# A change to a kernel

A Trainium2 kernel in raw Bass for eight cores. Each change is traced through the code before it is run; then its result is given, and at the end why.

## The inputs

From the reference program:

~~~python
kernel_name = 'mk_seq_postln_d1_jaxref_2048_3a6ed0'
~~~

The reference program's inputs, by name, type and shape, before any split over the cores:

~~~text
L0_attn_x: float32 [4, 2048, 2048]
L0_attn_Wq: float32 [2048, 2048]
L0_attn_Wk: float32 [2048, 2048]
L0_attn_Wv: float32 [2048, 2048]
L0_attn_Wo: float32 [2048, 2048]
L0_ffn_shared_w1: float32 [2, 2048, 1408]
L0_ffn_shared_b1: float32 [2, 1408]
L0_ffn_shared_w2: float32 [2, 1408, 2048]
L0_ffn_shared_b2: float32 [2, 2048]
L0_ffn_routed_w1: float32 [16, 2048, 1408]
L0_ffn_routed_b1: float32 [16, 1408]
L0_ffn_routed_w2: float32 [16, 1408, 2048]
L0_ffn_routed_b2: float32 [16, 2048]
L0_ffn_centroids: float32 [16, 2048]
L0_ffn_bias: float32 [16]
~~~

## The kernel

This version passes the check below. Parts that the changes do not touch are left out, as marked.

~~~python
import contextlib
import numpy as np
import ml_dtypes
import concourse.bass as bass
import concourse.mybir as mybir
from concourse.bass_utils import run_bass_kernel_spmd
F32 = mybir.dt.float32
BF16 = mybir.dt.bfloat16
I32 = mybir.dt.int32
U32 = mybir.dt.uint32
AF = mybir.ActivationFunctionType
ALU = mybir.AluOpType
AX = mybir.AxisListType
D = 2048
S = 2048
T = 1024
NT = 8
NH = 16
DH = 128
NF = 1408
FCH = 11
NR = 16
NE = 18
KR = 4
CAP = 320
LCAP = 384
INV = 0.08838834764831845
EPS = 1e-5
NEG = -1.0e30
EMPTY = 20000.0
NSLOT = 9
PRE_ATTN = 6
ENGINES = ("sync", "gpsimd", "tensor", "vector", "scalar")
SHARED = [(s, fc) for s in range(2) for fc in range(FCH)]
GROUPS = [SHARED[0:4], SHARED[4:8], SHARED[8:10], SHARED[10:12], SHARED[12:14],
          SHARED[14:16], SHARED[16:18], SHARED[18:22]]
FILL_AT = {0: 72, 3: 128, 5: 128, 7: 128, 9: 128, 11: 128}
TURN_AT = {(0, 4): 0, (0, 9): 1, (1, 4): 5}
PRE_EXPERTS = (0, 2, 4, 6, 8, 10, 12)
def pre_units():
    units = [("w1", s, fc) for s, fc in GROUPS[1]] + [("w2", s, fc) for s, fc in GROUPS[1]]
    for e in PRE_EXPERTS:
        units += [("w1", 2 + e, u) for u in range(FCH)] + [("w2", 2 + e, u) for u in range(FCH)]
    return units
PRE_UNITS = pre_units()
PRE_INDEX = {u: i for i, u in enumerate(PRE_UNITS)}
class SB:
    DMA_POOLS = {
# ... lines 49 to 54 left out
    def __init__(self):
        self.ops = {e: [] for e in ENGINES}
        self.cnt = {}
        self.pool_pos = {k: 0 for k in self.DMA_POOLS}
        self.emitted_wait = {}
    def branch_off(self):
        child = SB()
        child.cnt = dict(self.cnt)
        child.pool_pos = dict(self.pool_pos)
        child.emitted_wait = dict(self.emitted_wait)
        return child
    def dma(self, eng, fn, pool=None):
        pool = pool or eng
        sems = self.DMA_POOLS[pool]
        sem = sems[self.pool_pos[pool] % len(sems)]
        self.pool_pos[pool] += 1
        self.wait(eng, sem)
        self.do(eng, fn, sem, 16)
        return (sem, self.cnt[sem])
    def dma_total_marks(self, pool):
        return [(s, self.cnt.get(s, 0)) for s in self.DMA_POOLS[pool]]
    def wait_all(self, eng, marks):
        for s, v in marks:
            self.wait(eng, s, v)
    def do(self, eng, fn, sem=None, n=1):
        if sem is not None:
            self.cnt[sem] = self.cnt.get(sem, 0) + n
        self.ops[eng].append(("op", fn, sem, n))
    def wait(self, eng, sem, val=None):
        v = self.cnt.get(sem, 0) if val is None else val
        if v > 0 and self.emitted_wait.get((eng, sem), 0) < v:
            self.emitted_wait[(eng, sem)] = v
            self.ops[eng].append(("wait", sem, v))
    def mark(self, sem):
        return self.cnt.get(sem, 0)
    def vec(self, fn):
        self.do("vector", fn, "dv", 1)
        return ("dv", self.cnt["dv"])
    def vchain(self, fn):
        self.wait("vector", "dv")
        return self.vec(fn)
    def act(self, fn):
        self.do("scalar", fn, "ac", 1)
        return ("ac", self.cnt["ac"])
    def mm(self, fn, last):
        self.do("tensor", fn, "pe" if last else None, 1)
        return ("pe", self.cnt.get("pe", 0))
def kcount(i):
    return 256 * (i + 1)
def build_nc():
    nc = bass.Bass("TRN2", target_bir_lowering=False)
    xT = nc.dram_tensor("xT", [4 * 128, 16 * 512], F32, kind="ExternalInput").ap()
    xo = nc.dram_tensor("xo", [128, NT * D], F32, kind="ExternalInput").ap()
    wqkv = nc.dram_tensor("wqkv", [8 * 128, 3 * 4096], F32, kind="ExternalInput").ap()
    wo = nc.dram_tensor("wo", [128, 16 * D], F32, kind="ExternalInput").ap()
    w1x = nc.dram_tensor("w1x", [NE * 128, FCH * D], F32, kind="ExternalInput").ap()
    w2x = nc.dram_tensor("w2x", [NE * 128, FCH * D], F32, kind="ExternalInput").ap()
    b1x = nc.dram_tensor("b1x", [128, NE * FCH], F32, kind="ExternalInput").ap()
    b2x = nc.dram_tensor("b2x", [NE, D], F32, kind="ExternalInput").ap()
    cen = nc.dram_tensor("cen", [128, 16 * 16], F32, kind="ExternalInput").ap()
    m256 = nc.dram_tensor("m256", [128, 256], F32, kind="ExternalInput").ap()
    cbx = nc.dram_tensor("cbx", [128, 768], BF16, kind="ExternalInput").ap()
    cfx = nc.dram_tensor("cfx", [128, 192], F32, kind="ExternalInput").ap()
    out = nc.dram_tensor("out", [T, D], F32, kind="ExternalOutput").ap()
    u_scr = nc.dram_tensor("u_scr", [T, D], BF16).ap()
    y_scr = nc.dram_tensor("y_scr", [T * KR, D], F32).ap()
    list_scr = nc.dram_tensor("list_scr", [NR * LCAP, 1], F32).ap()
    wpre = nc.dram_tensor("wpre", [len(PRE_UNITS) * 128, D], BF16).ap()
    y_half = y_scr.rearrange("t (q c) -> (t q) c", q=2)
    y_quart = y_scr.rearrange("t (q c) -> (t q) c", q=4)
    ACOLS = 102400
    est = contextlib.ExitStack()
    def small(name, cols, dt):
        return est.enter_context(nc.sbuf_tensor(name, [128, cols], dt))
    ar = small("ar", ACOLS, BF16)
    cb_sb = small("cb_sb", 768, BF16)
    cf_sb = small("cf_sb", 192, F32)
    mask_sb = small("mask_sb", 256, BF16)
    cen_sb = small("cen_sb", 256, BF16)
    b1_sb = small("b1_sb", NE * FCH, F32)
    st_sb = small("st_sb", 16, F32)
    ln_sb = small("ln_sb", 64, F32)
    fill_sb = small("fill_sb", 48, F32)
    z_sb = small("z_sb", 128, F32)
    gk_sb = small("gk_sb", 32, F32)
    dest_sb = small("dest_sb", 32, U32)
    gidx_sb = small("gidx_sb", 48, U32)
    sidx_sb = small("sidx_sb", 96, U32)
    flag_sb = small("flag_sb", 8, I32)
    PP = est.enter_context(nc.psum_tensor("PP", [128, 4096], F32))
    ident_sb = cb_sb[:, 0:128]
    tri_sb = cb_sb[:, 128:256]
    ones_sb = cb_sb[:, 256:384]
    lower_sb = cb_sb[:, 384:640]
    zero_sb = cb_sb[:, 640:768]
    identf_sb = cf_sb[:, 0:128]
    ebase_sb = cf_sb[:, 128:144]
    bias_sb = cf_sb[:, 144:160]
    rid_sb = cf_sb[:, 160:192]
    negmx_sp = [st_sb[:, i:i + 1] for i in range(3)]
    lsum_sp = [st_sb[:, 3 + i:4 + i] for i in range(3)]
    linv_sp = [st_sb[:, 6 + i:7 + i] for i in range(3)]
    def carve(off, cols, dt=BF16):
        assert off + cols <= ACOLS
        v = ar[:, off:off + cols]
        return v.bitcast(dt) if dt != BF16 else v
    def psum_bank(b):
        return PP[:, b * 512:(b + 1) * 512]
    x_bf = carve(0, 32768)
# ... lines 164 to 181 left out
    G_bf = carve(80896, 1024)[0:NE, :]
    y_in = carve(98304, 4096, F32)
    def Hr(fc):
        return carve(29696 + fc * CAP, CAP) if fc < 9 else carve(79872 + (fc - 9) * CAP, CAP)
    big = [carve(69632, 2048), carve(71680, 2048)]
    tmp = [carve(73728 + 256 * i, 256, F32) for i in range(12)]
    sel_bf = carve(76800, 128)
    g_sb = carve(77056, 256, F32)
    def emit(plans):
        sb = SB()
        pre_mark = {}
        def precast(n):
            for unit in PRE_UNITS[len(pre_mark):len(pre_mark) + n]:
                kind, ge, u = unit
                k = PRE_INDEX[unit]
                src = w1x if kind == "w1" else w2x
                pre_mark[unit] = sb.dma("gpsimd", (lambda e, k=k, ge=ge, u=u, src=src: e.dma_start(
                    out=wpre[k * 128:(k + 1) * 128, :],
                    in_=src[ge * 128:(ge + 1) * 128, u * 2048:(u + 1) * 2048])), pool="pre")
# ... lines 201 to 204 left out
            sb.dma("gpsimd", lambda e: e.dma_start(out=cen_sb[:, :], in_=cen)),
            sb.dma("gpsimd", lambda e: e.dma_start(out=mask_sb[:, :], in_=m256)),
        ]
        sb.vec(lambda e: e.memset(fill_sb[:, :], EMPTY))
        sb.wait("sync", "dv")
        fill_mark = sb.dma("sync", lambda e: e.dma_start(out=list_scr.rearrange("(p j) c -> p (j c)", p=128),
                                                         in_=fill_sb[:, :]))
        def load_w(kind, g):
            c0 = "qkv".index(kind) * 4096
            return sb.dma("gpsimd", lambda e: e.dma_start(
                out=w_at[kind][:, :], in_=wqkv[g * 128:(g + 1) * 128, c0:c0 + 4096]))
        def load_x(c, hf):
            return sb.dma("gpsimd", lambda e: e.dma_start(
                out=x_bf[:, c * 8192 + hf * 4096: c * 8192 + (hf + 1) * 4096],
                in_=xT[c * 128:(c + 1) * 128, hf * 4096:(hf + 1) * 4096]))
# ... lines 220 to 231 left out
        BK_P = (4, 5)
        BK_T, BK_V = 6, 7
# ... lines 234 to 330 left out
        def next_w(kind, g):
            if g < 8:
                sb.wait("gpsimd", "pe", w_done[kind])
                w_ready[kind, g] = load_w(kind, g)
                precast(PRE_ATTN)
        for _ in proj_group(0):
            pass
        for kind in "qkv":
# ... lines 339 to 346 left out
        def fill(n):
            nonlocal fill_debt, fill_gen
            fill_debt += n
            while fill_debt > 0 and fill_gen is not None:
                got = next(fill_gen, None)
                if got is None:
                    fill_gen = None
                    break
                fill_debt -= got
            if fill_gen is None:
                fill_debt = 0.0
# ... lines 358 to 442 left out
        FILL_A, FILL_B, FILL_D = 3, 4, 4
# ... lines 444 to 477 left out
        for dn in range(4):
            wo_marks.append(sb.dma("gpsimd", (lambda e, dn=dn: e.dma_start(
                out=wo_sb[:, dn * 8192:(dn + 1) * 8192], in_=wo[:, dn * 8192:(dn + 1) * 8192]))))
        precast(len(PRE_UNITS))
        attn_pe = sb.mark("pe")
        attn_dv = sb.mark("dv")
        attn_ac = sb.mark("ac")
        order = [4, 5, 6, 0, 1, 2, 3, 7]
        xtm_ready = {}
        for ti in order:
            sb.wait("sync", "pe", proj_pe if ti in (4, 5, 6) else attn_pe)
            if ti not in (4, 5, 6):
                sb.wait("sync", "dv", attn_dv)
                sb.wait("sync", "ac", attn_ac)
            xtm_ready[ti] = sb.dma("sync", (lambda e, ti=ti: e.dma_start(
                out=x_tm[ti], in_=xo[:, ti * 2048:(ti + 1) * 2048])))
# ... lines 494 to 498 left out
        tp_free = {6: ("ac", attn_ac), 7: ("ac", ctx_evac_ac)}
        xhat_ready = {}
        gate_done = {}
        def ln_stats(ti, chunk):
            st = ln_sb[:, (ti % 2) * 32:(ti % 2) * 32 + 24]
            return sb.vchain(lambda e: e.bn_stats(st[:, chunk * 6:(chunk + 1) * 6],
                                                  x_tm[ti][:, chunk * 512:(chunk + 1) * 512]))
# ... lines 506 to 551 left out
        u_stored = []
        x2_ready = []
        def u_transpose(n, ti):
            par = n % 2
            sb.wait("tensor", *u_ready[ti])
            for half in range(2):
                bank = 6 + half
                sb.wait("tensor", *tp_free[bank])
                tb = psum_bank(bank).bitcast(BF16)
                for b in range(8):
                    dc = half * 8 + b
                    m = sb.mm((lambda e, b=b, dc=dc, tb=tb: e.transpose(
                        tb[:, b * 128:(b + 1) * 128], u_bf[par][:, dc * 128:(dc + 1) * 128], ident_sb)), b == 7)
                if half == 1:
                    u_freed[par] = u_freed[par] + [m]
                sb.wait("vector", *m)
                tp_free[bank] = sb.vec((lambda e, half=half, tb=tb: e.tensor_copy(
                    xhat3[:, half * 8:(half + 1) * 8, ti * 128:(ti + 1) * 128],
                    tb.rearrange("p (b t) -> p b t", b=8))))
            xhat_ready[ti] = tp_free[7]
        def gate_scores(ti):
            sb.wait("tensor", *xhat_ready[ti])
            for dc in range(16):
                m = sb.mm((lambda e, dc=dc: e.matmul(
                    PP[:, 5 * 512 + ti * 16: 5 * 512 + (ti + 1) * 16],
                    xhat[:, dc * 1024 + ti * 128: dc * 1024 + (ti + 1) * 128],
                    cen_sb[:, dc * 16:(dc + 1) * 16],
                    start=(dc == 0), stop=(dc == 15), skip_group_check=True)), dc == 15)
            gate_done[ti] = m
        sb.wait("tensor", "dv", attn_dv)
        for n, ti in enumerate(order):
# ... lines 583 to 589 left out
        ring = {"free": [], "plan": [], "at": {}, "load": {}, "used": [], "spare": None}
# ... lines 591 to 610 left out
        def pump():
            while ring["plan"] and ring["free"]:
                unit = ring["plan"].pop(0)
                slot, mark = ring["free"].pop(0)
                ring["at"][unit] = slot
                ring["load"][unit] = load_unit(unit, slot, mark)
            if not ring["plan"] and ring["spare"] is not None:
                ring["spare"] += ring["free"]
                ring["free"] = []
        def use(unit):
            if unit not in ring["used"]:
                ring["used"].append(unit)
            if plans is None:
                return ring_sb[0]
            sb.wait("tensor", *ring["load"][unit])
            return ring_sb[ring["at"][unit]]
        def release(unit, mark):
            if plans is None:
                return
            ring["free"].append((ring["at"].pop(unit), mark))
            pump()
        def set_plan(units):
            ring["plan"] = list(units)
            ring["used"] = []
            pump()
        rb = {}
        def take_bank():
            bank = next(iter(rb))
            sb.wait_all("tensor", rb.pop(bank))
            return bank
        def give_bank(bank, mark):
            rb[bank] = [mark]
        hs_free = [None]
        def w2_kind(ge):
            return "w2" if ge < 2 else "w2d"
        def dense_group(fcs, gate=None, bias2=False, after_tile=None, nt_outer=False):
            h_ready = {}
            pairs = [(j, nt) for j in range(len(fcs)) for nt in range(2)]
            if nt_outer:
                pairs = [(j, nt) for nt in range(2) for j in range(len(fcs))]
            for j, nt in pairs:
                ge, fc = fcs[j]
                bank = None
                for dc in range(16):
                    yield 1
                    if bank is None:
                        w = use(("w1", ge, fc))
                        bank = take_bank()
                        for ti in range(4 * nt, 4 * nt + 4):
                            sb.wait("tensor", *xhat_ready[ti])
                    m = sb.mm((lambda e, dc=dc, w=w, bank=bank, nt=nt: e.matmul(
                        psum_bank(bank), w[:, dc * 128:(dc + 1) * 128],
                        xhat[:, dc * 1024 + nt * 512: dc * 1024 + (nt + 1) * 512],
                        start=(dc == 0), stop=(dc == 15), skip_group_check=True)), dc == 15)
                sb.wait("scalar", *m)
                if hs_free[0] is not None:
                    sb.wait("scalar", *hs_free[0])
                h_ready[j] = sb.act((lambda e, j=j, nt=nt, bank=bank, c=ge * FCH + fc: e.activation(
                    Hs[j][:, nt * 512:(nt + 1) * 512], psum_bank(bank), AF.Relu, bias=b1_sb[:, c:c + 1])))
                give_bank(bank, h_ready[j])
                if nt == 1:
                    release(("w1", ge, fc), m)
            for ti in range(8):
                for dn in range(4):
                    bank = None
                    for j, (ge, fc) in enumerate(fcs):
                        yield 1
                        if bank is None:
                            bank = take_bank()
                        w = use((w2_kind(ge), ge, fc))
                        sb.wait("tensor", *h_ready[j])
                        last = j == len(fcs) - 1 and not bias2
                        m = sb.mm((lambda e, j=j, w=w, bank=bank, ti=ti, dn=dn, last=last: e.matmul(
                            psum_bank(bank), Hs[j][:, ti * 128:(ti + 1) * 128], w[:, dn * 512:(dn + 1) * 512],
                            start=(j == 0), stop=last, skip_group_check=True)), last)
                    if bias2:
                        w = use(("b2", 0, 0))
                        sb.wait("tensor", *g_ready)
                        m = sb.mm((lambda e, w=w, bank=bank, ti=ti, dn=dn: e.matmul(
                            psum_bank(bank), G_bf[:, ti * 128:(ti + 1) * 128], w[0:NE, dn * 512:(dn + 1) * 512],
                            start=False, stop=True, skip_group_check=True)), True)
                    sb.wait("vector", *m)
                    sb.wait("vector", *x2_ready[-1])
                    sc = 1.0 if gate is None else gate(ti)
                    xs = x_tm[ti][:, dn * 512:(dn + 1) * 512]
                    give_bank(bank, sb.vec((lambda e, xs=xs, bank=bank, sc=sc: e.scalar_tensor_tensor(
                        xs, psum_bank(bank), sc, xs, ALU.mult, ALU.add))))
                if after_tile is not None:
                    after_tile(ti)
            hs_free[0] = m
            for ge, fc in fcs:
                release((w2_kind(ge), ge, fc), m)
            if bias2:
                release(("b2", 0, 0), m)
        def final_norm(ti):
            for chunk in range(4):
                ln_stats(ti, chunk)
            m, rinv, bcol, _, _ = ln_scale(ti, False)
            sb.wait("scalar", *m)
            for hf in range(2):
                xs = x_tm[ti][:, hf * 1024:(hf + 1) * 1024]
                m = sb.act(lambda e, xs=xs: e.activation(xs, xs, AF.Identity, bias=bcol, scale=rinv))
                sb.wait("sync", *m)
                sb.dma("sync", (lambda e, xs=xs, hf=hf: e.dma_start(
                    out=out[ti * 128:(ti + 1) * 128, hf * 1024:(hf + 1) * 1024], in_=xs)), pool="store")
        def finish():
            for pool in ("store", "sync"):
                sb.wait_all("sync", sb.dma_total_marks(pool))
            for pool in ("gpsimd", "pre", "gs"):
                sb.wait_all("gpsimd", sb.dma_total_marks(pool))
        state = {"gen": None, "debt": 0.0}
        def spend(n):
            state["debt"] += n
            while state["debt"] > 0 and state["gen"] is not None:
                got = next(state["gen"], None)
                if got is None:
                    state["gen"] = None
                    break
                state["debt"] -= got
            if state["gen"] is None:
                state["debt"] = 0.0
        for dn in range(4):
            rb[dn] = [wo_free[dn]]
        set_plan(plans["common"] if plans else [])
        state["gen"] = dense_group(GROUPS[0], nt_outer=True)
        spend(40)
        u_transpose(7, order[7])
        spend(16)
        gate_scores(order[7])
        v8 = lambda ap: ap.rearrange("p (t e) -> p t e", t=8)
        v4 = lambda ap: ap.rearrange("p (t a b) -> p t a b", t=8, a=16)
        over = lambda ap, ax: v8(ap).unsqueeze(ax).to_broadcast([128, 8, 16, 16])
        per_e = lambda ap: ap.unsqueeze(1).to_broadcast([128, 8, 16])
        lower4 = lower_sb.rearrange("p (a b) -> p a b", a=16).unsqueeze(1).to_broadcast([128, 8, 16, 16])
# ... lines 745 to 749 left out
        rank, sel, kslot, gun, gsum, pos = tmp[0], tmp[1], tmp[2], tmp[3], tmp[4], tmp[5]
# ... lines 751 to 760 left out
        pbank = psum_bank(5)
# ... lines 762 to 768 left out
        for ti in range(8):
            pos_pe = sb.mm((lambda e, ti=ti: e.matmul(pbank[:, 128:144], ones_sb, sel_bf[:, ti * 16:(ti + 1) * 16],
                                                      start=(ti == 0), stop=(ti == 7), skip_group_check=True)), ti == 7)
        sb.vchain(lambda e: e.tensor_tensor(gun, z_sb[:, :], sel, ALU.mult))
        sb.vchain(lambda e: e.reduce_sum(gsum[:, 0:8], v8(gun), axis=AX.X))
        sb.vchain(lambda e: e.tensor_scalar(gsum[:, 0:8], gsum[:, 0:8], 1e-8, None, ALU.max))
        sb.vchain(lambda e: e.reciprocal(gsum[:, 0:8], gsum[:, 0:8]))
        gates_dv = sb.vchain(lambda e: e.tensor_tensor(
            v8(g_sb), v8(gun), gsum[:, 0:8].unsqueeze(2).to_broadcast([128, 8, 16]), ALU.mult))
        sb.vchain(lambda e: e.tensor_tensor(v4(big[0]), over(sel, 2), lower4, ALU.mult))
        sb.vchain(lambda e: e.reduce_sum(v8(kslot), v4(big[0]), axis=AX.X))
        sb.wait("vector", *pos_pe)
        sb.vchain(lambda e: e.reduce_max(gsum[:, 8:9], pbank[:, 128:144], axis=AX.X))
        flag_dv = sb.vchain(lambda e: e.tensor_scalar(flag_sb[:, 0:1], gsum[:, 8:9], CAP + 0.5, None, ALU.is_gt))
        sb.vchain(lambda e: e.tensor_tensor(v8(pos), v8(pbank[:, 0:128]), per_e(ebase_sb), ALU.add))
        sb.vchain(lambda e: e.tensor_tensor(pos, pos, sel, ALU.mult))
        for k in range(KR):
            dcol = tmp[6].rearrange("p (t k) -> p t k", k=KR)[:, 0:8, k]
            gcol = gk_sb[:, :].rearrange("p (t k) -> p t k", k=KR)[:, :, k]
            sb.vchain(lambda e, k=k: e.scalar_tensor_tensor(tmp[7], kslot, float(k), pos, ALU.is_equal, ALU.mult))
            sb.vchain(lambda e, dcol=dcol: e.reduce_sum(dcol, v8(tmp[7]), axis=AX.X))
            sb.vchain(lambda e, k=k: e.scalar_tensor_tensor(tmp[8], kslot, float(k), g_sb, ALU.is_equal, ALU.mult))
            sb.vchain(lambda e, gcol=gcol: e.reduce_sum(gcol, v8(tmp[8]), axis=AX.X))
        dest_dv = sb.vchain(lambda e: e.tensor_copy(dest_sb[:, :], tmp[6][:, 0:32]))
        spend(24)
        sb.wait("tensor", *gates_dv)
        gbk = [psum_bank(6), psum_bank(7)]
        for ti in range(8):
            sb.wait("tensor", *tp_free[6 + ti // 4])
            gt_pe = sb.mm((lambda e, ti=ti: e.transpose(
                gbk[ti // 4][0:16, (ti % 4) * 128:(ti % 4 + 1) * 128], g_sb[:, ti * 16:(ti + 1) * 16],
                identf_sb)), ti == 7)
        sb.vchain(lambda e: e.memset(G_bf, 1.0))
        sb.wait("vector", *gt_pe)
        sb.vchain(lambda e: e.tensor_copy(G_bf[0:16, 0:512], gbk[0][0:16, :]))
        g_ready = sb.vec(lambda e: e.tensor_copy(G_bf[0:16, 512:1024], gbk[1][0:16, :]))
        spend(100000)
        common_used = ring["used"] + ([("w1", s, fc) for s, fc in GROUPS[1]] + [("w2", s, fc) for s, fc in GROUPS[1]])
        assert not ring["plan"]
        rb.update({4: [flag_dv], 5: [dest_dv], 6: [g_ready], 7: [g_ready]})
        root = sb
        for eng in ENGINES:
            root.wait(eng, *flag_dv)
        saved = ({k: (dict(v) if k in ("at", "load") else v and list(v)) for k, v in ring.items()},
                 {b: list(v) for b, v in rb.items()}, list(hs_free))
        sb = root.branch_off()
        ring["spare"] = []
        set_plan([u for u in plans["dense"] if u not in ring["at"]] if plans else [])
# ... lines 817 to 826 left out
        finish()
        dense_ops, dense_used = sb.ops, ring["used"]
        sb = root.branch_off()
        ring, rb, hs_free = saved
        saved = None
        set_plan([u for u in plans["sparse"] if u not in ring["at"]] if plans else [])
        IOA = bass.IndirectOffsetOnAxis
        limit_regs = {}
        def limit(e, value):
            if value not in limit_regs:
                limit_regs[value] = e.to_reg(value)
            return limit_regs[value]
        sb.wait("gpsimd", *dest_dv)
        sb.wait("gpsimd", *fill_mark)
        for c in range(8 * KR):
            sb.dma("gpsimd", (lambda e, c=c: e.indirect_dma_start(
                out=list_scr, out_offset=IOA(ap=dest_sb[:, c:c + 1], axis=0),
                in_=rid_sb[:, c:c + 1], in_offset=None,
                bounds_check=limit(e, NR * LCAP - 1), oob_is_err=False)), pool="gs")
        sb.wait_all("gpsimd", sb.dma_total_marks("gs"))
        list_rows = list_scr.rearrange("(e s) c -> e (s c)", e=16)
        lrow = tmp[9]
        list_marks = []
        for r0, s0, n, c0 in ((0, 0, 128, 0), (16, 128, 128, 0), (32, 256, 64, 0), (32, 256, 64, 64)):
            list_marks.append(sb.dma("gpsimd", (lambda e, r0=r0, s0=s0, n=n, c0=c0: e.dma_start(
                out=lrow[r0:r0 + 16, c0:c0 + n], in_=list_rows[:, s0:s0 + n])), pool="gs"))
        def chain_groups():
            for grp in GROUPS[1:-1]:
                yield from dense_group(grp)
        l2_free = [rb.pop(b) for b in range(5)]
        state["gen"] = chain_groups()
        spend(len(GROUPS[1]) * 32)
        bank = take_bank()
        sb.wait_all("tensor", list_marks)
        m = sb.mm(lambda e, bank=bank: e.transpose(psum_bank(bank)[:, 0:48], lrow[0:48, :], identf_sb[0:48, 0:48]), True)
        sb.wait("vector", *m)
        rf, ri = tmp[10], tmp[11].bitcast(U32)
        sb.vec(lambda e, bank=bank: e.tensor_copy(rf[:, 0:48], psum_bank(bank)[:, 0:48]))
        m = sb.vec(lambda e, bank=bank: e.tensor_copy(ri[:, 0:48], psum_bank(bank)[:, 0:48]))
        give_bank(bank, m)
        gidx_ready = sb.vchain(lambda e: e.tensor_scalar(gidx_sb[:, :], ri[:, 0:48], 1023, None, ALU.bitwise_and))
        for h in range(2):
            sb.vec(lambda e, h=h: e.tensor_scalar(sidx_sb[:, h * 48:h * 48 + 32], rf[:, 0:32], 2.0, float(h),
                                                  ALU.mult, ALU.add))
# ... lines 871 to 878 left out
        def gather(j):
            sb.wait("gpsimd", *gidx_ready)
            sb.wait_all("gpsimd", u_stored)
            if xg_free[0] is not None:
                sb.wait("gpsimd", *xg_free[0])
# ... lines 884 to 891 left out
        def turn_batch(j, b):
            dcs = range(3 * b, min(3 * b + 3, 16))
            bank = take_bank()
            tb = psum_bank(bank).bitcast(BF16)
            for n, dc in enumerate(dcs):
                for t in range(3):
                    rows = 128 if t < 2 else 64
                    if b == 0 and n == 0:
                        sb.wait("tensor", *xg_ready[j][t])
                    m = sb.mm((lambda e, n=n, dc=dc, t=t, rows=rows: e.transpose(
                        tb[:, n * CAP + t * 128: n * CAP + t * 128 + rows],
                        xg[t][0:rows, dc * 128:(dc + 1) * 128], ident_sb[0:rows, 0:rows])),
                        n == len(dcs) - 1 and t == 2)
            sb.wait("vector", *m)
            if xgT_free[0] is not None:
                sb.wait("vector", *xgT_free[0])
            w = len(dcs) * CAP
            d0 = dcs[0] * CAP
            m2 = sb.vec(lambda e: e.tensor_copy(xgT[:, d0:d0 + w], tb[:, 0:w]))
            give_bank(bank, m2)
            xgT_ready[j, b] = m2
            if b == 5:
                xg_free[0] = m
                if j + 1 < NR:
                    gather(j + 1)
        gather(0)
        spend(40)
        for b in range(6):
            turn_batch(0, b)
            if b % 2:
                spend(6)
        hr_ready = {}
        hr_free = None
        y_freed = [[], []]
# ... lines 926 to 928 left out
        def have_ybuf():
            spare = dict(ring["spare"])
            for s in sorted(spare):
                if s in spare and s + 1 in spare:
                    ybufs.append([carve(2048 * s, 4096, F32), spare.pop(s), spare.pop(s + 1)])
            ring["spare"] = list(spare.items())
            return len(ybufs) > 0
        def combine_load(k, ti):
            buf, m0, m1 = ybufs.pop(0)
            for m in (m0, m1):
                if m is not None:
                    sb.wait("sync", *m)
            for i in range(13 + k):
                sb.wait_all("sync", y_done[i])
            for m in u_stored[-2:]:
                sb.wait("sync", *m)
            r0 = k * T + ti * 128
            return buf, sb.dma("sync", lambda e: e.dma_start(out=buf, in_=y_scr[r0:r0 + 128, :]))
        def combine_add(k, ti, buf, mark):
            sb.wait("vector", *mark)
            col = gk_sb[:, ti * KR + k: ti * KR + k + 1]
            m = sb.vchain(lambda e: e.scalar_tensor_tensor(x_tm[ti], buf, col, x_tm[ti], ALU.mult, ALU.add))
            ybufs.append([buf, m, None])
        pend = []
        def combine_step(k, step):
            n = step - 2
            if n >= 0 and n % 4 == 0 and n // 4 < 8 and have_ybuf():
                pend.append((k, n // 4) + combine_load(k, n // 4))
            if n >= 3 and (n - 3) % 4 == 0 and pend:
                combine_add(*pend.pop(0))
        for j in range(NR):
# ... lines 960 to 962 left out
            def tick(n):
                nonlocal step
                spend(n)
                if 13 <= j < 16:
                    combine_step(j - 13, step)
                step += 1
# ... lines 969 to 986 left out
            for h in range(2):
# ... lines 988 to 1018 left out
                for eng in ("vector", "scalar"):
                    sb.wait(eng, *m)
                    sb.wait_all(eng, y_freed[h])
                ev = {}
                for b in range(5):
# ... lines 1024 to 1045 left out
            hr_free = m
            while pend:
                combine_add(*pend.pop(0))
            if j == 12:
                spend(100000)
        gen = dense_group(GROUPS[-1], bias2=True, after_tile=final_norm)
        ybufs.append([carve(23552, 4096, F32), xg_free[0], None])
# ... lines 1053 to 1064 left out
        sparse_ops, sparse_used = sb.ops, ring["used"]
# ... lines 1066 to 1068 left out
    common_ops, dense_ops, sparse_ops, _ = emit(orders)
# ... lines 1070 to 1072 left out
    for name in names:
        sems[name] = sem_stack.enter_context(nc.semaphore(name))
    def play(e, items):
        merged = []
        for item in items:
            if item[0] == "wait" and merged and merged[-1][0] == "wait" and merged[-1][1] == item[1]:
                merged[-1] = item
            else:
                merged.append(item)
        for item in merged:
            if item[0] == "op":
                _, fn, sem, n = item
                ins = fn(e)
                if sem is not None:
                    ins.then_inc(sems[sem], n)
            else:
                e.wait_ge(sems[item[1]], item[2])
    with nc.Block() as blk:
        def runner(eng):
            def _run(e):
                play(e, common_ops[eng])
                flag = e.value_load(flag_sb[0:1, 0:1])
                with e.If(flag > 0):
                    play(e, dense_ops[eng])
                with e.If(flag < 1):
                    play(e, sparse_ops[eng])
            return _run
        blk.sync(runner("sync"))
        blk.gpsimd(runner("gpsimd"))
# ... lines 1102 to 1107 left out
def _host_inputs(inputs):
# ... lines 1109 to 1124 left out
    ebias = np.asarray(inputs["L0_ffn_bias"], dtype=f32)
    def qk_lay(W):
        r = W.reshape(16, 128, 8, 2, 128).transpose(2, 1, 0, 3, 4)
        return np.ascontiguousarray(r.reshape(8, 128, 4096))
    wq_l, wk_l, wv_l = qk_lay(Wq), qk_lay(Wk), qk_lay(Wv)
    wqkv = np.ascontiguousarray(
        np.concatenate([wq_l, wk_l, wv_l], axis=2).reshape(1024, 12288))
# ... lines 1132 to 1142 left out
    cen_l = np.ascontiguousarray(cen.T.reshape(16, 128, 16).transpose(1, 0, 2).reshape(128, 256))
    k_i, m_i = np.arange(128)[:, None], np.arange(128)[None, :]
    e_i = np.arange(16)
    cbx = np.zeros((128, 768), dtype=f32)
    cbx[:, 0:128] = k_i == m_i
    cbx[:, 128:256] = k_i < m_i
    cbx[:, 256:384] = 1.0
    cbx[:, 384:640] = (e_i[None, :] < e_i[:, None]).astype(f32).reshape(1, 256)
    cbx = cbx.astype(bf)
    cfx = np.zeros((128, 192), dtype=f32)
    cfx[:, 0:128] = k_i == m_i
    cfx[:, 128:144] = e_i * LCAP
    cfx[:, 144:160] = ebias
    for ti in range(8):
        for k in range(KR):
            cfx[:, 160 + ti * KR + k] = k * T + ti * 128 + np.arange(128)
    r_idx = np.arange(128)[:, None]
    masks = []
    for p in range(2):
# ... lines 1162 to 1179 left out
def kernel(**inputs):
    in_maps = _host_inputs(inputs)
    nc = build_nc()
    res = run_bass_kernel_spmd(nc, in_maps, core_ids=list(range(8)))
    full = np.empty((4, 2048, 2048), dtype=np.float32)
    for c in range(8):
        b, p = c // 2, c % 2
        o = np.asarray(res.results[c]["out"]).reshape(8, 128, 2048)
        blocks = full[b].reshape(16, 128, 2048)
        blocks[p::2] = o
    return full
~~~

## The check

Each version is built for the chip and then run in the instruction-level simulator with its race detector on. The run must end, and the outputs must be finite and agree with the reference within bounds. A version can fail by a data race, a semaphore race, a deadlock, NaN or inf, wrong values, a read of memory that it has not written, or a refusal by the build. The simulator fills memory that was never written with NaN and refuses most reads of bytes that still belong to an earlier tile.

## Change 1, to the kernel above

~~~diff
--- before.py
+++ after.py
@@ -27,16 +27,19 @@
 INV = 0.08838834764831845
 EPS = 1e-5
 NEG = -1.0e30
-EMPTY = 20000.0
+EMPTY = 16384.0
+SHIFT = 160.0
+FAR = 30000.0
 NSLOT = 9
 PRE_ATTN = 6
+PRE_WO = 16
 ENGINES = ("sync", "gpsimd", "tensor", "vector", "scalar")
 SHARED = [(s, fc) for s in range(2) for fc in range(FCH)]
 GROUPS = [SHARED[0:4], SHARED[4:8], SHARED[8:10], SHARED[10:12], SHARED[12:14],
           SHARED[14:16], SHARED[16:18], SHARED[18:22]]
-FILL_AT = {0: 72, 3: 128, 5: 128, 7: 128, 9: 128, 11: 128}
+FILL_AT = {0: 72, 3: 64, 7: 64, 11: 64, 12: 64, 13: 128, 14: 128, 15: 128}
 TURN_AT = {(0, 4): 0, (0, 9): 1, (1, 4): 5}
-PRE_EXPERTS = (0, 2, 4, 6, 8, 10, 12)
+PRE_EXPERTS = (0, 2, 4, 6, 8, 10, 14)
 def pre_units():
     units = [("w1", s, fc) for s, fc in GROUPS[1]] + [("w2", s, fc) for s, fc in GROUPS[1]]
     for e in PRE_EXPERTS:
@@ -113,12 +116,11 @@
     b2x = nc.dram_tensor("b2x", [NE, D], F32, kind="ExternalInput").ap()
     cen = nc.dram_tensor("cen", [128, 16 * 16], F32, kind="ExternalInput").ap()
     m256 = nc.dram_tensor("m256", [128, 256], F32, kind="ExternalInput").ap()
-    cbx = nc.dram_tensor("cbx", [128, 768], BF16, kind="ExternalInput").ap()
-    cfx = nc.dram_tensor("cfx", [128, 192], F32, kind="ExternalInput").ap()
+    cbx = nc.dram_tensor("cbx", [128, 1088], BF16, kind="ExternalInput").ap()
+    cfx = nc.dram_tensor("cfx", [128, 160], F32, kind="ExternalInput").ap()
     out = nc.dram_tensor("out", [T, D], F32, kind="ExternalOutput").ap()
     u_scr = nc.dram_tensor("u_scr", [T, D], BF16).ap()
     y_scr = nc.dram_tensor("y_scr", [T * KR, D], F32).ap()
-    list_scr = nc.dram_tensor("list_scr", [NR * LCAP, 1], F32).ap()
     wpre = nc.dram_tensor("wpre", [len(PRE_UNITS) * 128, D], BF16).ap()
     y_half = y_scr.rearrange("t (q c) -> (t q) c", q=2)
     y_quart = y_scr.rearrange("t (q c) -> (t q) c", q=4)
@@ -127,17 +129,15 @@
     def small(name, cols, dt):
         return est.enter_context(nc.sbuf_tensor(name, [128, cols], dt))
     ar = small("ar", ACOLS, BF16)
-    cb_sb = small("cb_sb", 768, BF16)
-    cf_sb = small("cf_sb", 192, F32)
+    cb_sb = small("cb_sb", 1088, BF16)
+    cf_sb = small("cf_sb", 160, F32)
     mask_sb = small("mask_sb", 256, BF16)
     cen_sb = small("cen_sb", 256, BF16)
     b1_sb = small("b1_sb", NE * FCH, F32)
     st_sb = small("st_sb", 16, F32)
     ln_sb = small("ln_sb", 64, F32)
-    fill_sb = small("fill_sb", 48, F32)
     z_sb = small("z_sb", 128, F32)
     gk_sb = small("gk_sb", 32, F32)
-    dest_sb = small("dest_sb", 32, U32)
     gidx_sb = small("gidx_sb", 48, U32)
     sidx_sb = small("sidx_sb", 96, U32)
     flag_sb = small("flag_sb", 8, I32)
@@ -147,10 +147,11 @@
     ones_sb = cb_sb[:, 256:384]
     lower_sb = cb_sb[:, 384:640]
     zero_sb = cb_sb[:, 640:768]
+    iota_sb = cb_sb[:, 768:1088]
     identf_sb = cf_sb[:, 0:128]
-    ebase_sb = cf_sb[:, 128:144]
-    bias_sb = cf_sb[:, 144:160]
-    rid_sb = cf_sb[:, 160:192]
+    bias_sb = cf_sb[:, 128:144]
+    low_sb = cf_sb[:, 144:152]
+    tile_sb = cf_sb[:, 152:160]
     negmx_sp = [st_sb[:, i:i + 1] for i in range(3)]
     lsum_sp = [st_sb[:, 3 + i:4 + i] for i in range(3)]
     linv_sp = [st_sb[:, 6 + i:7 + i] for i in range(3)]
@@ -187,6 +188,9 @@
     tmp = [carve(73728 + 256 * i, 256, F32) for i in range(12)]
     sel_bf = carve(76800, 128)
     g_sb = carve(77056, 256, F32)
+    lrow = carve(77312, 2 * LCAP, F32)
+    vz = carve(23552, 4096)
+    one_hot = [carve(98304 + CAP * i, CAP) for i in range(12)]
     def emit(plans):
         sb = SB()
         pre_mark = {}
@@ -205,10 +209,6 @@
             sb.dma("gpsimd", lambda e: e.dma_start(out=cen_sb[:, :], in_=cen)),
             sb.dma("gpsimd", lambda e: e.dma_start(out=mask_sb[:, :], in_=m256)),
         ]
-        sb.vec(lambda e: e.memset(fill_sb[:, :], EMPTY))
-        sb.wait("sync", "dv")
-        fill_mark = sb.dma("sync", lambda e: e.dma_start(out=list_scr.rearrange("(p j) c -> p (j c)", p=128),
-                                                         in_=fill_sb[:, :]))
         def load_w(kind, g):
             c0 = "qkv".index(kind) * 4096
             return sb.dma("gpsimd", lambda e: e.dma_start(
@@ -478,7 +478,7 @@
         for dn in range(4):
             wo_marks.append(sb.dma("gpsimd", (lambda e, dn=dn: e.dma_start(
                 out=wo_sb[:, dn * 8192:(dn + 1) * 8192], in_=wo[:, dn * 8192:(dn + 1) * 8192]))))
-        precast(len(PRE_UNITS))
+        precast(PRE_WO)
         attn_pe = sb.mark("pe")
         attn_dv = sb.mark("dv")
         attn_ac = sb.mark("ac")
@@ -732,6 +732,7 @@
         for dn in range(4):
             rb[dn] = [wo_free[dn]]
         set_plan(plans["common"] if plans else [])
+        precast(len(PRE_UNITS))
         state["gen"] = dense_group(GROUPS[0], nt_outer=True)
         spend(40)
         u_transpose(7, order[7])
@@ -769,43 +770,66 @@
         for ti in range(8):
             pos_pe = sb.mm((lambda e, ti=ti: e.matmul(pbank[:, 128:144], ones_sb, sel_bf[:, ti * 16:(ti + 1) * 16],
                                                       start=(ti == 0), stop=(ti == 7), skip_group_check=True)), ti == 7)
+        sb.vchain(lambda e: e.tensor_tensor(v4(big[0]), over(sel, 2), lower4, ALU.mult))
+        sb.vchain(lambda e: e.reduce_sum(v8(kslot), v4(big[0]), axis=AX.X))
+        sb.wait("vector", *pos_pe)
+        sb.vchain(lambda e: e.reduce_max(gsum[:, 8:9], pbank[:, 128:144], axis=AX.X))
+        flag_dv = sb.vchain(lambda e: e.tensor_scalar(flag_sb[:, 0:1], gsum[:, 8:9], CAP + 0.5, None, ALU.is_gt))
+        sb.vchain(lambda e: e.tensor_scalar(pos, sel, -FAR, FAR - SHIFT, ALU.mult, ALU.add))
+        pos_dv = sb.vchain(lambda e: e.tensor_tensor(pos, pos, pbank[:, 0:128], ALU.add))
+        sb.vchain(lambda e: e.memset(vz, 0.0))
+        vz3 = vz.rearrange("p (t c) -> p t c", t=8)
+        low_at, high_at = vz3[:, :, 0:511:34], vz3[:, :, 1:512:34]
+        sb.vchain(lambda e: e.tensor_copy(low_at, low_sb.unsqueeze(2).to_broadcast([128, 8, 16])))
+        vz_dv = sb.vchain(lambda e: e.scalar_tensor_tensor(
+            high_at, v8(kslot), 8.0, tile_sb.unsqueeze(2).to_broadcast([128, 8, 16]), ALU.mult, ALU.add))
+        oh_free = [None] * len(one_hot)
+        sb.wait("tensor", *vz_dv)
+        sb.wait("tensor", *pos_dv)
+        sb.wait_all("vector", u_stored)
+        for n in range(16 * 8):
+            ei, ti = divmod(n, 8)
+            buf = n % len(one_hot)
+            if oh_free[buf] is not None:
+                sb.wait("vector", *oh_free[buf])
+            m = sb.vec(lambda e, buf=buf, c=ti * 16 + ei: e.tensor_scalar(
+                one_hot[buf], iota_sb, pos[:, c:c + 1], None, ALU.is_equal))
+            if ti == 0:
+                spend(6)
+            sb.wait("tensor", *m)
+            oh_free[buf] = sb.mm((lambda e, buf=buf, n=n, c=ti * 512 + ei * 32: e.matmul(
+                pbank[0:32, 0:CAP], vz[:, c:c + 32], one_hot[buf],
+                start=(n == 0), stop=(n == 127), skip_group_check=True)), True)
+        list_pe = oh_free[127 % len(one_hot)]
+        sb.wait("vector", *list_pe)
+        sb.vec(lambda e: e.tensor_copy(lrow[0:32, 0:CAP], pbank[0:32, 0:CAP]))
+        list_dv = sb.vec(lambda e: e.tensor_copy(lrow[0:32, CAP:LCAP], pbank[0:32, 256:CAP]))
         sb.vchain(lambda e: e.tensor_tensor(gun, z_sb[:, :], sel, ALU.mult))
         sb.vchain(lambda e: e.reduce_sum(gsum[:, 0:8], v8(gun), axis=AX.X))
         sb.vchain(lambda e: e.tensor_scalar(gsum[:, 0:8], gsum[:, 0:8], 1e-8, None, ALU.max))
         sb.vchain(lambda e: e.reciprocal(gsum[:, 0:8], gsum[:, 0:8]))
         gates_dv = sb.vchain(lambda e: e.tensor_tensor(
             v8(g_sb), v8(gun), gsum[:, 0:8].unsqueeze(2).to_broadcast([128, 8, 16]), ALU.mult))
-        sb.vchain(lambda e: e.tensor_tensor(v4(big[0]), over(sel, 2), lower4, ALU.mult))
-        sb.vchain(lambda e: e.reduce_sum(v8(kslot), v4(big[0]), axis=AX.X))
-        sb.wait("vector", *pos_pe)
-        sb.vchain(lambda e: e.reduce_max(gsum[:, 8:9], pbank[:, 128:144], axis=AX.X))
-        flag_dv = sb.vchain(lambda e: e.tensor_scalar(flag_sb[:, 0:1], gsum[:, 8:9], CAP + 0.5, None, ALU.is_gt))
-        sb.vchain(lambda e: e.tensor_tensor(v8(pos), v8(pbank[:, 0:128]), per_e(ebase_sb), ALU.add))
-        sb.vchain(lambda e: e.tensor_tensor(pos, pos, sel, ALU.mult))
         for k in range(KR):
-            dcol = tmp[6].rearrange("p (t k) -> p t k", k=KR)[:, 0:8, k]
             gcol = gk_sb[:, :].rearrange("p (t k) -> p t k", k=KR)[:, :, k]
-            sb.vchain(lambda e, k=k: e.scalar_tensor_tensor(tmp[7], kslot, float(k), pos, ALU.is_equal, ALU.mult))
-            sb.vchain(lambda e, dcol=dcol: e.reduce_sum(dcol, v8(tmp[7]), axis=AX.X))
             sb.vchain(lambda e, k=k: e.scalar_tensor_tensor(tmp[8], kslot, float(k), g_sb, ALU.is_equal, ALU.mult))
-            sb.vchain(lambda e, gcol=gcol: e.reduce_sum(gcol, v8(tmp[8]), axis=AX.X))
-        dest_dv = sb.vchain(lambda e: e.tensor_copy(dest_sb[:, :], tmp[6][:, 0:32]))
-        spend(24)
+            gk_dv = sb.vchain(lambda e, gcol=gcol: e.reduce_sum(gcol, v8(tmp[8]), axis=AX.X))
+        spend(100000)
+        gbk = [take_bank(), take_bank()]
         sb.wait("tensor", *gates_dv)
-        gbk = [psum_bank(6), psum_bank(7)]
         for ti in range(8):
-            sb.wait("tensor", *tp_free[6 + ti // 4])
             gt_pe = sb.mm((lambda e, ti=ti: e.transpose(
-                gbk[ti // 4][0:16, (ti % 4) * 128:(ti % 4 + 1) * 128], g_sb[:, ti * 16:(ti + 1) * 16],
+                psum_bank(gbk[ti // 4])[0:16, (ti % 4) * 128:(ti % 4 + 1) * 128], g_sb[:, ti * 16:(ti + 1) * 16],
                 identf_sb)), ti == 7)
         sb.vchain(lambda e: e.memset(G_bf, 1.0))
         sb.wait("vector", *gt_pe)
-        sb.vchain(lambda e: e.tensor_copy(G_bf[0:16, 0:512], gbk[0][0:16, :]))
-        g_ready = sb.vec(lambda e: e.tensor_copy(G_bf[0:16, 512:1024], gbk[1][0:16, :]))
-        spend(100000)
+        sb.vchain(lambda e: e.tensor_copy(G_bf[0:16, 0:512], psum_bank(gbk[0])[0:16, :]))
+        g_ready = sb.vec(lambda e: e.tensor_copy(G_bf[0:16, 512:1024], psum_bank(gbk[1])[0:16, :]))
+        give_bank(gbk[0], g_ready)
+        give_bank(gbk[1], g_ready)
         common_used = ring["used"] + ([("w1", s, fc) for s, fc in GROUPS[1]] + [("w2", s, fc) for s, fc in GROUPS[1]])
         assert not ring["plan"]
-        rb.update({4: [flag_dv], 5: [dest_dv], 6: [g_ready], 7: [g_ready]})
+        rb.update({4: [flag_dv], 5: [list_dv], 6: [tp_free[6]], 7: [tp_free[7]]})
         root = sb
         for eng in ENGINES:
             root.wait(eng, *flag_dv)
@@ -836,20 +860,6 @@
             if value not in limit_regs:
                 limit_regs[value] = e.to_reg(value)
             return limit_regs[value]
-        sb.wait("gpsimd", *dest_dv)
-        sb.wait("gpsimd", *fill_mark)
-        for c in range(8 * KR):
-            sb.dma("gpsimd", (lambda e, c=c: e.indirect_dma_start(
-                out=list_scr, out_offset=IOA(ap=dest_sb[:, c:c + 1], axis=0),
-                in_=rid_sb[:, c:c + 1], in_offset=None,
-                bounds_check=limit(e, NR * LCAP - 1), oob_is_err=False)), pool="gs")
-        sb.wait_all("gpsimd", sb.dma_total_marks("gs"))
-        list_rows = list_scr.rearrange("(e s) c -> e (s c)", e=16)
-        lrow = tmp[9]
-        list_marks = []
-        for r0, s0, n, c0 in ((0, 0, 128, 0), (16, 128, 128, 0), (32, 256, 64, 0), (32, 256, 64, 64)):
-            list_marks.append(sb.dma("gpsimd", (lambda e, r0=r0, s0=s0, n=n, c0=c0: e.dma_start(
-                out=lrow[r0:r0 + 16, c0:c0 + n], in_=list_rows[:, s0:s0 + n])), pool="gs"))
         def chain_groups():
             for grp in GROUPS[1:-1]:
                 yield from dense_group(grp)
@@ -857,14 +867,23 @@
         state["gen"] = chain_groups()
         spend(len(GROUPS[1]) * 32)
         bank = take_bank()
-        sb.wait_all("tensor", list_marks)
-        m = sb.mm(lambda e, bank=bank: e.transpose(psum_bank(bank)[:, 0:48], lrow[0:48, :], identf_sb[0:48, 0:48]), True)
+        sb.wait("tensor", *list_dv)
+        for c in range(3):
+            m = sb.mm((lambda e, bank=bank, c=c: e.transpose(
+                psum_bank(bank)[:, c * 32:(c + 1) * 32], lrow[0:32, c * 128:(c + 1) * 128], identf_sb[0:32, 0:32])),
+                c == 2)
         sb.wait("vector", *m)
-        rf, ri = tmp[10], tmp[11].bitcast(U32)
-        sb.vec(lambda e, bank=bank: e.tensor_copy(rf[:, 0:48], psum_bank(bank)[:, 0:48]))
-        m = sb.vec(lambda e, bank=bank: e.tensor_copy(ri[:, 0:48], psum_bank(bank)[:, 0:48]))
+        parts = psum_bank(bank)[:, 0:96].rearrange("p (n c) -> p n c", c=2)
+        rf, void, ri = tmp[9][:, 0:48], tmp[10][:, 0:48], tmp[11].bitcast(U32)[:, 0:48]
+        sb.vec(lambda e: e.tensor_copy(rf, parts[:, :, 0]))
+        sb.vec(lambda e: e.tensor_scalar(void, parts[:, :, 1], 0.0, EMPTY - 0.0, ALU.is_equal, ALU.mult))
+        sb.vchain(lambda e: e.tensor_tensor(rf, rf, void, ALU.add))
+        m = sb.vchain(lambda e: e.tensor_scalar(void, parts[:, :, 1], 128.0, -128.0, ALU.mult, ALU.add))
         give_bank(bank, m)
-        gidx_ready = sb.vchain(lambda e: e.tensor_scalar(gidx_sb[:, :], ri[:, 0:48], 1023, None, ALU.bitwise_and))
+        sb.vchain(lambda e: e.tensor_scalar(void, void, 0.0, None, ALU.max))
+        sb.vchain(lambda e: e.tensor_tensor(rf, rf, void, ALU.add))
+        sb.vchain(lambda e: e.tensor_copy(ri, rf))
+        gidx_ready = sb.vchain(lambda e: e.tensor_scalar(gidx_sb[:, :], ri, T - 1 + int(EMPTY), None, ALU.bitwise_and))
         for h in range(2):
             sb.vec(lambda e, h=h: e.tensor_scalar(sidx_sb[:, h * 48:h * 48 + 32], rf[:, 0:32], 2.0, float(h),
                                                   ALU.mult, ALU.add))
@@ -918,8 +937,7 @@
         spend(40)
         for b in range(6):
             turn_batch(0, b)
-            if b % 2:
-                spend(6)
+            spend(3)
         hr_ready = {}
         hr_free = None
         y_freed = [[], []]
@@ -1046,7 +1064,7 @@
             hr_free = m
             while pend:
                 combine_add(*pend.pop(0))
-            if j == 12:
+            if j == NR - 1:
                 spend(100000)
         gen = dense_group(GROUPS[-1], bias2=True, after_tile=final_norm)
         ybufs.append([carve(23552, 4096, F32), xg_free[0], None])
@@ -1092,10 +1110,10 @@
             def _run(e):
                 play(e, common_ops[eng])
                 flag = e.value_load(flag_sb[0:1, 0:1])
+                with e.If(flag < 1):
+                    play(e, sparse_ops[eng])
                 with e.If(flag > 0):
                     play(e, dense_ops[eng])
-                with e.If(flag < 1):
-                    play(e, sparse_ops[eng])
             return _run
         blk.sync(runner("sync"))
         blk.gpsimd(runner("gpsimd"))
@@ -1143,19 +1161,18 @@
     cen_l = np.ascontiguousarray(cen.T.reshape(16, 128, 16).transpose(1, 0, 2).reshape(128, 256))
     k_i, m_i = np.arange(128)[:, None], np.arange(128)[None, :]
     e_i = np.arange(16)
-    cbx = np.zeros((128, 768), dtype=f32)
+    cbx = np.zeros((128, 1088), dtype=f32)
     cbx[:, 0:128] = k_i == m_i
     cbx[:, 128:256] = k_i < m_i
     cbx[:, 256:384] = 1.0
     cbx[:, 384:640] = (e_i[None, :] < e_i[:, None]).astype(f32).reshape(1, 256)
+    cbx[:, 768:1088] = np.arange(CAP) - SHIFT
     cbx = cbx.astype(bf)
-    cfx = np.zeros((128, 192), dtype=f32)
+    cfx = np.zeros((128, 160), dtype=f32)
     cfx[:, 0:128] = k_i == m_i
-    cfx[:, 128:144] = e_i * LCAP
-    cfx[:, 144:160] = ebias
-    for ti in range(8):
-        for k in range(KR):
-            cfx[:, 160 + ti * KR + k] = k * T + ti * 128 + np.arange(128)
+    cfx[:, 128:144] = ebias
+    cfx[:, 144:152] = k_i
+    cfx[:, 152:160] = np.arange(8) + 1
     r_idx = np.arange(128)[:, None]
     masks = []
     for p in range(2):
~~~

### Trace

**Step 1. Hunks in order.**
- Constants: `EMPTY` becomes 16384, `SHIFT`, `FAR` and `PRE_WO` are new. `FILL_AT` is spread differently (sum 712 before and after), and expert 12 becomes 14 in `PRE_EXPERTS`.
- Inputs: `cbx` is 1088 wide and `cfx` 160. `list_scr`, `fill_sb`, `dest_sb`, `ebase_sb` and `rid_sb` go. `iota_sb`, `low_sb`, `tile_sb`, `lrow`, `vz` and `one_hot` arrive.
- The fill DMA goes. `precast` is split around `set_plan(plans["common"])`.
- Routing: the list is built by 128 matmuls in bank 5. The gate transposes take two banks of `rb`. The marks of banks 5, 6 and 7 change.
- Sparse: the scatter and list loads go, three transposes decode `lrow`, and the `gidx_sb` mask changes.
- Spends: `spend(3)` per batch, and the flush moves from `j == 12` to `j == NR - 1`. The two `If` blocks swap. The host fills the new columns.

**Step 2. Precast.** Is a `wpre` unit loaded before its cast is issued? `PRE_UNITS` has 8 + 7·22 = 162 units. GROUPS[1] fills the first eight and is cast by the earliest calls. The common plan holds only GROUPS[0] and GROUPS[1]. Expert units are first planned in the branches, after `precast(len(PRE_UNITS))`. `load_unit` is left out, but every unit has a `pre_mark` by then.

**Step 3. Where the new buffers lie.** `one_hot[11]` ends at 98304 + 12·320 = 102144, below 102400. It shares 98304 with `y_in`, and `sb.wait_all("vector", u_stored)` precedes the first write, which suggests `u_bf` lies there. PE reads of `u_bf` end with `u_transpose(7)`, whose `m` the vector engine waited on. `vz` spans 23552 to 27648, inside `x_bf`. Earlier PE readers are below that same `pe` count. `lrow` spans 77312 to 78080. `g_sb` ends at 77312 and `Hr(9)` starts at 79872, so no printed buffer meets it. The full carve list is left out.

**Step 4. Values of `vz`.** `0:511:34` gives 0, 34, …, 510, which is 16 columns. Column 34e is 32e + 2e, so it is row 2e of block e; the high parts take 2e + 1. Low is the partition, 0 to 127. High is 8·kslot + ti + 1, at most 32 for a chosen expert and 40 otherwise. All are exact in bf16. The zero fill, the low copy and the high write are each `vchain`, so each waits for the one before.

**Step 5. Positions.** For a selected token: −30000 + 29840 = −160, plus its rank. Unselected tokens sit near 29840. `iota_sb` holds −160 to 159, exact in bf16, so a rank below 320 matches one column. Do `sb.vec` compares read `pos` too early? The later `memset(vz)` is a `vchain` and waited for `pos_dv`, which closes it.

**Step 6. The loop.** n = 0: compare into buffer 0, `spend(6)`, PE waits for it, matmul with start. n = 12: the vector engine waits for matmul 0 before rewriting buffer 0. n = 127: stop, buffer 7. `oh_free[127 % 12]` is that last mark. Could the first matmul hit bank 5 while the vector engine reads it? PE waits `vz_dv`, which is later than `pos_dv` and the `reduce_max`. `spend` uses `rb` banks 0 to 3, so the open group in bank 5 keeps its bits. Shapes: stationary [128, 32], moving [128, 320], output [32, 320], one bank. All waits point backwards in one emission order, so no cycle arises.

**Step 7. Gate banks.** After `spend(100000)` the four banks are back in `rb`. Two `take_bank` calls wait on their marks, and both return with `g_ready`. Banks 6 and 7 carry their last copy, and bank 5 carries `list_dv`, the second reader. The pop of banks 0 to 4 still finds its keys.

**Step 8. Decode.** Columns 256 to 319 are copied twice into 256 to 383, as the removed fourth load did. Transpose c puts row 2e + b at 32c + 2e + b, so `parts` gives index 16c + e. A filled entry is p + 128·(8k + ti), the old `rid` value. An empty one has high 0 and becomes 16384. `rf` and `void` updates are chained, and the bank is given after its last PSUM read. Scatter indices of empties remain far outside `y_scr`.

**Step 9. Empty gather rows.** The mask is 17407, so an empty entry stays 16384, where 20000 & 1023 was row 544. Whether `gather` skips it depends on its left-out `bounds_check`. The printed `limit` helper is keyed by value, which fits such bounds, but nothing printed shows it. If rows are skipped, `xg` keeps old bytes. The guard on `ybufs` at 23552 suggests `xg` lies there, an area `vz` and `x_bf` have written with finite bf16. Such columns feed only rows that the scatter drops.

**Step 10. The late flush.** Any chain work left now runs while `combine_step` adds into `x_tm` for j = 13 to 15. `combine_add` is a `vchain`, so it waits for dense adds before it. The reverse is weaker: a dense add uses plain `sb.vec` and waits for its matmul. The Trainium skill says a same-engine read after write is not safe without a wait. A dense add on the same tile right after `combine_add` would be covered only through a bank mark taken later than it. With banks rotating oldest first, adds some places later are covered, while an adjacent one on the same tile is not. The per-tick spend amounts are left out, so neither the leftover nor such a meeting is shown.

**Step 11. Branches.** Every engine waits `flag_dv` before `value_load`, and the conditions `flag < 1` and `flag > 0` exclude each other. Child plans inherit counts and waits. The removed `fill_mark` wait had no other printed user; `dest_dv` was also bank 5's mark, where `list_dv` now stands.

**Step 12. Weighing.** No printed line shows a certain fault. The riskiest new access is the rewrite of `one_hot[buf]` under PE, closed by `sb.wait("vector", *oh_free[buf])`. What remains open is a possible vector race in step 10 and the unseen gather bound in step 9. The forecast is a pass.

Verdict before the run: it passes the check (chance of passing: 66 in 100).

### Result

The version failed with a data race.

~~~text
RaceCondition: Single-core race (core 0)
READ(ar) without proper synchronization with prior op WRITE(ar) which is DVE instruction #1170, but this READ is only synchronized with DVE instructions through #1169.
Prior Instruction I-36213 : DVE TensorScalarPtr out=[dt.float32@ar_set+40960:[[51200, 128], [1, 2048]]] in=[dt.float32@ar_set+49152:[[51200, 128], [1, 2048]], dt.float32@gk_sb_set+16:[[32, 128], [1, 1]], dt.float32@ar_set+40960:[[51200, 128], [1, 2048]]] op0=AluOpType.mult reverse0=False op1=AluOpType.add reverse1=False apply_transpose=False is_tensor_scalar_addr=False is_scalar_tensor_tensor=True is_tensor_tensor_scan=False negate_second_output=False  update:S[dv]++1
Current Instruction I-36219 : DVE TensorScalarPtr out=[dt.float32@ar_set+40960:[[51200, 128], [1, 512]]] in=[dt.float32@PP_set+2560:[[4096, 128], [1, 512]], 1, dt.float32@ar_set+40960:[[51200, 128], [1, 512]]] op0=AluOpType.mult reverse0=False op1=AluOpType.add reverse1=False apply_transpose=False is_tensor_scalar_addr=False is_scalar_tensor_tensor=True is_tensor_tensor_scan=False negate_second_output=False  update:S[dv]++1
~~~

## Trying a fix

Step 10 found it. DVE #1170 is `combine_add` for k = 0, tile 4 (`gk_sb` column 16). I-36219 is the dense add of that tile's first 512 columns from bank 5, synchronized only through #1169. The dense add needs `combine_add`'s mark.

~~~diff
--- before.py
+++ after.py
@@ -967,4 +967,5 @@
             col = gk_sb[:, ti * KR + k: ti * KR + k + 1]
             m = sb.vchain(lambda e: e.scalar_tensor_tensor(x_tm[ti], buf, col, x_tm[ti], ALU.mult, ALU.add))
+            x2_ready.append(m)
             ybufs.append([buf, m, None])
         pend = []
~~~

Every dense add already waits for `x2_ready[-1]`, so it now waits for the newest `combine_add`; `combine_add` itself waits for all earlier vector work. The mark precedes its waiter in the vector queue, so no cycle arises. The dense branch is emitted earlier and sees no new mark. What remains is a left-out use of `x2_ready`, likely harmless, or a later fault such as the gather bound that the race hid. Chance of passing: 86 in 100.

The patched version passed the check.

The pass confirms that the appended mark closes the reported race. It cures the fault but adds more order than needed: a dense add waits for the newest `combine_add`, also one of another tile. It gives up that overlap and keeps the late flush. The forecast's "likely harmless" is a guess about left-out uses of `x2_ready`. The passing run reported no fault at any other place. The patched version was not run on a chip.

## Why change 1 failed

The race detector's message decides it: between this same-engine write, DVE #1170, and the read in I-36219 there was no wait or explicit drain that covers #1170. Before the change, the spends of `FILL_AT`, which ended at expert 11, had emptied the chain before the first `combine_step`, and the flush at `if j == 12:` stood behind them; the new `FILL_AT` leaves chain work for j = 13 to 15.

Chip harm is unclear (not run): the measured stale columns are a writer's tail, while this read begins at its head. A dn = 3 pair would be closer to that measurement.

The trace in hindsight. Step 10 reached the real pair, then set it aside: "neither the leftover nor such a meeting is shown". Step 12 ranked it only as "a possible vector race" and forecast a pass. It also called the rewrite of `one_hot[buf]` the riskiest new access, which the message does not concern.

It was assumed that an unproved meeting would not occur. The printed code pointed the other way. Moving the flush to j = 15 has an effect only if work remains. `combine_step` leads to `combine_add` for up to eight tiles at each of three values of k, so up to 24 times, and while chain work remains a dense add that closely follows one can rest on an older bank mark. Only a matching tile is then needed, and no printed line keeps the two sweeps apart.

The open gather bound of step 9 is not in the message. The patched version does not alter those decode lines, and it passed.

To carry over. When a flush that stood between two in-place accumulations into the same tiles is moved later, check both directions for a wait on the other's last write; a chained write on one side does not order a plain VectorE add that follows it.
